# A change to a kernel

A Trainium2 kernel in raw Bass. Each change is traced through the code before it is run; then its result is given, and at the end why.

## The inputs

From the reference program:

~~~python
kernel_name = 'mk_seq_preln_d2_jaxref_r8_4ccac1'
~~~

The reference program's inputs, by name, type and shape:

~~~text
L0_attn_x: float32 [4, 1024, 128]
L0_attn_cpe1_w: float32 [128, 1, 3]
L0_attn_cpe1_b: float32 [128]
L0_attn_norm1_g: float32 [128]
L0_attn_norm1_b: float32 [128]
L0_attn_in_w: float32 [128, 128]
L0_attn_in_b: float32 [128]
L0_attn_actp_w: float32 [128, 128]
L0_attn_actp_b: float32 [128]
L0_attn_dwc_w: float32 [128, 1, 3]
L0_attn_dwc_b: float32 [128]
L0_attn_qk_w: float32 [128, 256]
L0_attn_qk_b: float32 [256]
L0_attn_lepe_w: float32 [128, 1, 3]
L0_attn_lepe_b: float32 [128]
L0_attn_out_w: float32 [128, 128]
L0_attn_out_b: float32 [128]
L0_attn_cpe2_w: float32 [128, 1, 3]
L0_attn_cpe2_b: float32 [128]
L0_attn_norm2_g: float32 [128]
L0_attn_norm2_b: float32 [128]
L0_attn_fc1_w: float32 [128, 512]
L0_attn_fc1_b: float32 [512]
L0_attn_fc2_w: float32 [512, 128]
L0_attn_fc2_b: float32 [128]
L0_ffn_centroids: float32 [64, 128]
L0_ffn_expert_biases: float32 [64]
L0_ffn_Ws_up: float32 [128, 64]
L0_ffn_Ws_down: float32 [64, 128]
L0_ffn_W_up: float32 [64, 128, 64]
L0_ffn_W_down: float32 [64, 64, 128]
L1_attn_Wq: float32 [128, 128]
L1_attn_Wk: float32 [128, 128]
L1_attn_Wv: float32 [128, 128]
L1_attn_Wo: float32 [128, 128]
L1_attn_bo: float32 [128]
L1_ffn_centroids: float32 [8, 128]
L1_ffn_ln_g: float32 [128]
L1_ffn_ln_b: float32 [128]
L1_ffn_w1: float32 [8, 128, 512]
L1_ffn_b1: float32 [8, 512]
L1_ffn_w2: float32 [8, 512, 128]
L1_ffn_b2: float32 [8, 128]
~~~

## The kernel

This version passes the check below. Parts that the changes do not touch are left out, as marked.

~~~python
import math
from contextlib import ExitStack
import concourse.bass as bass
import numpy as np
from concourse import mybir
from concourse.alu_op_type import AluOpType as ALU
ACT = mybir.ActivationFunctionType
AX = mybir.AxisListType
F32 = mybir.dt.float32
BF16 = mybir.dt.bfloat16
P = 128
BATCH, SEQ, CH = 4, 1024, 128
TILES = SEQ // P
EPS = 1e-5
HEADS, HEAD = 16, 8
BANK = 512
HALVES = SEQ // BANK
HID = 4 * CH
# ... lines 19 to 21 left out
class Signal:
    live = []
    def __init__(self, ctx, nc, name, per=1):
        self.sem = nc.alloc_semaphore(name)
        Signal.live.append(self.sem)
        self.per = per
    def at(self, turn, k=1):
        return turn * self.per + k
# ... lines 30 to 35 left out
    for sem in Signal.live:
        nc.release_semaphore(sem)
    Signal.live.clear()
class Norm:
    def __init__(self, ctx, nc, name, buffers, per):
        self.summed = Signal(ctx, nc, name + "_summed", per)
        self.centered = Signal(ctx, nc, name + "_centered", per)
        self.squared = Signal(ctx, nc, name + "_squared", per)
        self.varied = Signal(ctx, nc, name + "_varied", per)
        self.logged = Signal(ctx, nc, name + "_logged", per)
        self.rooted = Signal(ctx, nc, name + "_rooted", per)
        self.scaled = Signal(ctx, nc, name + "_scaled", per)
        self.sums, self.cent, self.sq, self.var, self.log, self.rstd, self.eps = buffers
    def center(self, nc, dve, t, k, x):
        nc.vector.reduce_sum(self.sums[:, :], x, axis=AX.X).then_inc(self.summed.sem, 1)
        dve.wait_ge(self.summed.sem, self.summed.at(t, k))
        nc.vector.scalar_tensor_tensor(
            out=self.cent[:, :, :], in0=self.sums[:, :].unsqueeze(2).broadcast_to([P, TILES, CH]),
            scalar=-1.0 / CH, in1=x, op0=ALU.mult, op1=ALU.add).then_inc(self.centered.sem, 1)
# ... lines 55 to 60 left out
    def root(self, nc, act, t, k, load=True):
# ... lines 62 to 64 left out
        nc.scalar.activation(self.log[:, :], self.var[:, :], ACT.Ln, bias=self.eps[:, 0:1],
                             scale=1.0 / CH).then_inc(self.logged.sem, 1)
        act.wait_ge(self.logged.sem, self.logged.at(t, k))
        nc.scalar.activation(self.rstd[:, :], self.log[:, :], ACT.Exp, scale=-0.5).then_inc(self.rooted.sem, 1)
    def scale(self, nc, dve, t, k, out):
        dve.wait_ge(self.rooted.sem, self.rooted.at(t, k))
        nc.vector.tensor_tensor(out, self.cent[:, :, :], self.rstd[:, :].unsqueeze(2).broadcast_to([P, TILES, CH]),
                                ALU.mult).then_inc(self.scaled.sem, 1)
VECS, MATS1, MATS2, MATS3, MATS4 = {}, {}, {}, {}, {}
for table, items in (
# ... lines 75 to 78 left out
    (MATS1, [("ident", P), ("rope", P), ("rope_t", P), ("block", P), ("block16", HEADS),
             ("actp_w", CH), ("in_w", CH), ("qk_w", 2 * CH), ("out_w", CH), ("fc1_w", HID), ("fc2_w", HID)]),
    (MATS2, [("cent", E0), ("bias", E0), ("shared_up", F0), ("shared_down", CH),
             ("up", E0 * F0), ("down", E0 * F0)]),
    (MATS3, [("wq", CH), ("wk", CH), ("wv", CH), ("wo", CH), ("spread", CH), ("bo", CH)]),
    (MATS4, [("cent1", 8), ("ones", P), ("same", P), ("before", P), ("copies", 16), ("offsets", 8)]),
):
    at = 0
# ... lines 87 to 93 left out
def mat(tensor, table, name, k=0, width=None, rows=P):
    a, b = table[name]
    if width is not None:
        a, b = a + k * width, a + (k + 1) * width
    return tensor[0:rows, a:b]
def linear_attention_block(nc, x, vecs, m1, eps):
    with ExitStack() as ctx:
        def sb(name, shape, dt=F32):
            return ctx.enter_context(nc.sbuf_tensor(name, shape, dt))
        def sig(name, per=1):
            return Signal(ctx, nc, name, per)
# ... lines 105 to 109 left out
        buffers = (sb("la_sums", [P, TILES]), sb("la_cent", [P, TILES, CH]), sb("la_sq", [P, TILES, CH]),
                   sb("la_var", [P, TILES]), sb("la_log", [P, TILES]), sb("la_rstd", [P, TILES]), eps)
        ln = Norm(ctx, nc, "la_ln", buffers, 3)
        y_tm = sb("la_y", [P, TILES, CH])
# ... lines 114 to 124 left out
        k_tm, v_tm = sb("la_ktm", [P, TILES, CH]), sb("la_vtm", [P, TILES, CH])
        ksum, kmean = sb("la_ksum", [P, 1]), sb("la_kmean", [P, HEADS])
        kv = [sb(f"la_kv{n}", [P, P]) for n in range(3)]
        den, z = sb("la_den", [P, TILES * HEADS]), sb("la_z", [P, TILES * HEADS])
        z_wide = sb("la_zw", [P, TILES * HEADS, HEAD])
# ... lines 130 to 148 left out
        with nc.Block() as block:
            @block.tensor
            def _(pe):
                with pe.Fori(0, BATCH) as b:
                    def transposes(out_tm, src, done):
                        for t in range(TILES):
                            last = nc.tensor.transpose(out_tm[:, t, :], src[:, t, :] if len(src.shape) == 3
                                                       else src[:, t * P:(t + 1) * P], ident)
# ... lines 157 to 172 left out
                    for n, dst in enumerate((psA, psB)):
                        product(dst, mat(m1, MATS1, "qk_w", n, CH), v_pad[:, 1:SEQ + 1], qk_mm)
# ... lines 175 to 184 left out
                    for n, name in enumerate(("rope_t", "rope")):
# ... lines 186 to 189 left out
                    for t in range(TILES):
                        last = nc.tensor.matmul(psC[:, t * HEADS:(t + 1) * HEADS], q_cm[:, t * P:(t + 1) * P],
# ... lines 192 to 205 left out
                    for n in range(HALVES):
                        cols = slice(n * BANK, (n + 1) * BANK)
# ... lines 208 to 212 left out
                        for k in range(HIDS):
                            pe.wait_ge(fc1_ready.sem, fc1_ready.at(b, n * HIDS + k + 1))
                            last = nc.tensor.matmul(ps[:, n, :], mat(m1, MATS1, "fc2_w", k, CH), hidden[:, k, :],
# ... lines 216 to 221 left out
            def _(act):
                with act.Fori(0, BATCH) as b:
                    def func(out, src, f, done, **more):
                        nc.scalar.activation(out, src, f, **more).then_inc(done.sem, 1)
# ... lines 226 to 235 left out
                    for n, (src, e, r) in enumerate(((psA, e_q, r_q), (psB, e_k, r_k))):
                        act.wait_ge(qk_mm.sem, qk_mm.at(b, n + 1))
                        func(e[:, :], src, ACT.Exp, qk_parts, bias=vec(vecs, "qk_b", n))
                        func(r[:, :], src, ACT.Relu, qk_parts, bias=vec(vecs, "qk_b", n))
# ... lines 240 to 252 left out
            def _(dve):
                for n, pad in enumerate((u_pad, x2_pad, xi_pad, v_pad)):
                    nc.vector.memset(pad[:, 0:1], 0.0).then_inc(edges.sem, 1)
                    nc.vector.memset(pad[:, SEQ + 1:SEQ + 2], 0.0).then_inc(edges.sem, 1)
                for n, name in enumerate(("cpe1_w", "cpe2_w")):
# ... lines 258 to 260 left out
                with dve.Fori(0, BATCH) as b:
# ... lines 262 to 290 left out
                    for n, (e, r, out) in enumerate(((e_q, r_q, q_cm), (e_k, r_k, k_cm))):
# ... lines 292 to 298 left out
                    nc.vector.tensor_scalar(kmean[:, :], mat(m1, MATS1, "block16"), ksum[:, 0:1], 1.0 / SEQ,
# ... lines 300 to 308 left out
                    link(nc.vector.tensor_scalar(den[:, :], psC[:, 0:TILES * HEADS], 1e-6, None, ALU.add))
                    link(nc.vector.reciprocal(z[:, :], den[:, :]))
                    nc.vector.tensor_copy(z_wide[:, :, :], z[:, :].unsqueeze(2).broadcast_to([P, TILES * HEADS, HEAD])
# ... lines 312 to 341 left out
def expert_mixture_block(nc, x, m2, pick, ident_b, m1, eps):
    UNITS = PAIRS + 1
    ALL = HALVES * UNITS
    with ExitStack() as ctx:
        def sb(name, shape, dt=F32):
            return ctx.enter_context(nc.sbuf_tensor(name, shape, dt))
        def sig(name, per=1):
            return Signal(ctx, nc, name, per)
# ... lines 350 to 356 left out
        buffers = (sb("mx_sums", [P, TILES]), sb("mx_cent", [P, TILES, CH]), sb("mx_sq", [P, TILES, CH]),
                   sb("mx_var", [P, TILES]), sb("mx_log", [P, TILES]), sb("mx_rstd", [P, TILES]), eps)
        ln = Norm(ctx, nc, "mx_ln", buffers, 1)
        y_tm = sb("mx_y", [P, TILES, CH])
# ... lines 361 to 379 left out
        with nc.Block() as block:
            @block.tensor
            def _(pe):
                with pe.Fori(0, BATCH) as b:
# ... lines 384 to 393 left out
                    for t in range(TILES):
                        cols = slice(t * P, (t + 1) * P)
# ... lines 396 to 400 left out
                    for n in range(ALL + 1):
                        if n < ALL:
                            half, j = divmod(n, UNITS)
                            cols = slice(half * BANK, (half + 1) * BANK)
# ... lines 405 to 418 left out
                        if n:
                            half, j = divmod(n - 1, UNITS)
                            pe.wait_ge(hw_ready.sem, hw_ready.at(b, n))
                            if j == 0:
                                nc.tensor.matmul(ps[:, half, :], mat(m2, MATS2, "shared_down", rows=F0),
                                                 hw[0:F0, (n - 1) % 3, :], start=True, stop=False
                                                 ).then_inc(down_mm.sem, 1)
                            else:
                                nc.tensor.matmul(ps[:, half, :], mat(m2, MATS2, "down", j - 1, CH),
# ... lines 428 to 435 left out
            def _(act):
                with act.Fori(0, BATCH) as b:
# ... lines 438 to 443 left out
                    for n in range(ALL):
                        half, j = divmod(n, UNITS)
                        rows = P if j else F0
                        act.wait_ge(up_mm.sem, up_mm.at(b, n + 1))
                        if n >= 3:
                            act.wait_ge(hw_ready.sem, hw_ready.at(b, n - 2))
                        nc.scalar.activation(h[0:rows, n % 3, :], ps[0:rows, 2 + n % 2, :], ACT.Silu
                                             ).then_inc(silu_ready.sem, 1)
                        if j == UNITS - 1:
                            act.wait_ge(down_mm.sem, down_mm.at(b, n + 1))
                            nc.scalar.activation(out_cm[:, half * BANK:(half + 1) * BANK], ps[:, half, :], ACT.Copy
                                                 ).then_inc(out_ready.sem, 1)
            @block.vector
            def _(dve):
                with dve.Fori(0, BATCH) as b:
                    made = [0]
                    def link(ins):
                        made[0] += 1
                        ins.then_inc(chain.sem, 1)
                        dve.wait_ge(chain.sem, chain.at(b, made[0]))
                    x_b = x[:, bass.ds(b * TILES, TILES), :]
                    ln.center(nc, dve, b, 1, x_b)
                    ln.variance(nc, dve, b, 1)
                    ln.scale(nc, dve, b, 1, y_tm[:, :, :])
                    dve.wait_ge(aff_mm.sem, aff_mm.at(b))
                    dve.wait_ge(sig_ready.sem, sig_ready.at(b))
                    link(nc.vector.tensor_tensor(biased[:, :, :], aff_ps,
                                                 mat(m2, MATS2, "bias").unsqueeze(1).broadcast_to([P, TILES, E0]),
                                                 ALU.add))
                    nc.vector.memset(held[:, :], 0.0)
                    for t in range(TILES):
                        nc.vector.max(best[:, t, :], biased[:, t, :]).then_inc(best_ready.sem, 1)
                    dve.wait_ge(best_ready.sem, best_ready.at(b, TILES))
                    nc.vector.memset(held[:, :], 0.0).then_inc(kept_ready.sem, 1)
                    for t in range(TILES):
                        nc.vector.match_replace(kept[:, t, :], best[:, t, :], biased[:, t, :], -3.0e38
                                                ).then_inc(kept_ready.sem, 1)
                    dve.wait_ge(kept_ready.sem, kept_ready.at(b, TILES + 1))
                    link(nc.vector.tensor_tensor(rest[:, :, :], kept[:, :, :], biased[:, :, :], ALU.not_equal))
                    link(nc.vector.tensor_tensor(rest[:, :, :], rest[:, :, :], sigm[:, :, :], ALU.mult))
                    link(nc.vector.reduce_sum(total[:, :], rest[:, :, :], axis=AX.X))
                    link(nc.vector.tensor_scalar(total[:, :], total[:, :], 1e-8, None, ALU.add))
                    link(nc.vector.reciprocal(inverse[:, :], total[:, :]))
                    link(nc.vector.tensor_tensor(rest[:, :, :], rest[:, :, :],
                                                 inverse[:, :].unsqueeze(2).broadcast_to([P, TILES, E0]), ALU.mult))
                    for part in (hm[:, :, 0, :], hm[:, :, 1, :]):
                        link(nc.vector.tensor_copy(part, rest[:, :, :]))
                        link(nc.vector.tensor_tensor(rest[:, :, :], rest[:, :, :], part, ALU.subtract))
                    nc.vector.tensor_copy(lo[:, :, :], rest[:, :, :]).then_inc(parts_ready.sem, 1)
                    dve.wait_ge(parts_t.sem, parts_t.at(b))
                    link(nc.vector.tensor_copy(hm_cm[:, :], weights_hm_ps))
                    nc.vector.tensor_copy(lo_cm[:, :], weights_lo_ps).then_inc(weights_ready.sem, 1)
                    for n in range(ALL):
                        half, j = divmod(n, UNITS)
                        dve.wait_ge(silu_ready.sem, silu_ready.at(b, n + 1))
                        if n >= 3:
                            dve.wait_ge(down_mm.sem, down_mm.at(b, n - 2))
                        if j == 0:
                            nc.vector.tensor_copy(hw[0:F0, n % 3, :], h[0:F0, n % 3, :]).then_inc(hw_ready.sem, 1)
                        else:
                            dve.wait_ge(pick_mm.sem, pick_mm.at(b, half * PAIRS + j))
                            nc.vector.tensor_tensor(hw[:, n % 3, :], ps[:, 4 + n % 2, :], h[:, n % 3, :], ALU.mult
                                                    ).then_inc(hw_ready.sem, 1)
                    dve.wait_ge(out_t.sem, out_t.at(b))
                    nc.vector.tensor_tensor(x_b, high_tm, x_b, ALU.add).then_inc(x_ready.sem, 1)
                    chain.used = made[0]
        assert chain.used == CHAIN, chain.used
ENTROPY_POLY = (-0.037, 0.481, -2.3, 4.917, -1.791)
PARTS = 3
STACK = PARTS * PARTS * HEAD
ROWS2 = STACK + PARTS
VW = 32
GROUP = 4
UNITS1 = HEADS * TILES
PACKS = [(0,), (1, 7), (2, 6), (3, 5), (4,)]
UNITS2 = HEADS * len(PACKS)
def pieces(pack, edge_of_query):
    out, at = [], 0
    for j in pack:
        q = j * P
        while q < SEQ:
            w = min(SEQ - q, BANK - at % BANK)
            if edge_of_query:
                w = min(w, BANK - q % BANK)
# ... lines 528 to 533 stand in the diff
            return ctx.enter_context(nc.sbuf_tensor(name, shape, dt))
        def sig(name, per=1):
            return Signal(ctx, nc, name, per)
        ps = ctx.enter_context(nc.psum_tensor("sa_ps", [P, 8, BANK], F32))
        def slot(k):
            return ps[:, 2 * k:2 * k + 2, :].rearrange("p a n -> p (a n)")
        def tiles_of(flat):
            return flat.rearrange("p (t c) -> p t c", t=TILES)
        buffers = (sb("sa_sums", [P, TILES]), sb("sa_cent", [P, TILES, CH]), sb("sa_sq", [P, TILES, CH]),
                   sb("sa_var", [P, TILES]), sb("sa_log", [P, TILES]), sb("sa_rstd", [P, TILES]), eps)
        ln = Norm(ctx, nc, "sa_ln", buffers, 1)
        y_tm = sb("sa_y", [P, TILES, CH])
        a_cm = sb("sa_a", [P, SEQ])
        q_cm = sb("sa_q", [P, SEQ])
        left = buffers[2][:, :, :].rearrange("p t c -> p (t c)")
        acc_sb = buffers[1][:, :, :].rearrange("p t c -> p (t c)")
        k_cm = y_tm[:, :, :].rearrange("p t c -> p (t c)")
        att_tm = y_tm[:, :, :].rearrange("p t (h d) -> p t h d", h=HEADS)
        parts = [sb(f"sa_parts{n}", [P, PARTS, SEQ], BF16) for n in range(2)]
        shift_parts = parts[1][0:HEADS, :, :]
        q_stack, k_stack, q2_stack = (sb(f"sa_{n}s", [ROWS2, HEADS, SEQ], BF16) for n in ("q", "k", "q2"))
        values = sb("sa_v", [P, TILES, HEADS, VW])
        nmax, sums, floor, prod = (sb(f"sa_{n}", [P, TILES, HEADS]) for n in ("nmax", "sum", "floor", "prod"))
        ent, poly, beta, log_sum = (sb(f"sa_{n}", [P, TILES, HEADS]) for n in ("ent", "poly", "beta", "lsum"))
        beta_hm, shift_hm = sb("sa_bh", [HEADS, SEQ]), sb("sa_sh", [HEADS, SEQ])
        e, lg = sb("sa_e", [P, 3, SEQ]), sb("sa_lg", [P, 2, SEQ])
        p_t = e
        inv = sb("sa_inv", [P, TILES, GROUP])
        spill = [nc.dram_tensor(f"sa_spill{n}", [PARTS, P, SEQ], BF16).ap() for n in range(3)]
        spill_shift = nc.dram_tensor("sa_spill_shift", [PARTS, HEADS, SEQ], BF16).ap()
# ... lines 564 to 575 stand in the diff
        acc_copied, acc_t, att_ready = sig("sa_acc_c", GROUPS), sig("sa_acc_t", GROUPS), sig("sa_attr", GROUPS)
        att_t, att_copied, o_mm, x_ready = sig("sa_att_t"), sig("sa_att_c"), sig("sa_o"), sig("sa_xr")
        CHAIN = 33
        chain = sig("sa_chain", CHAIN)
        ident = mat(m1, MATS1, "ident")
        mask_q, mask_k = masks[:, 0:P], masks[:, P:2 * P]
        with nc.Block() as block:
            @block.sync
            def _(sp):
                sp.wait_ge(ready.sem, 4)
                with sp.Fori(0, BATCH) as b:
# ... lines 587 to 612 stand in the diff
                with pe.Fori(0, BATCH) as b:
                    pe.wait_ge(ln.scaled.sem, ln.scaled.at(b))
                    for t in range(TILES):
                        last = nc.tensor.transpose(tiles_of(slot(0))[:, t, :], y_tm[:, t, :], ident)
                    last.then_inc(a_t.sem, 1)
                    pe.wait_ge(a_ready.sem, a_ready.at(b))
                    for k, name in enumerate(("wq", "wk")):
                        for n in range(HALVES):
                            cols = slice(n * BANK, (n + 1) * BANK)
                            last = nc.tensor.matmul(slot(1 + k)[:, cols], mat(m3, MATS3, name), a_cm[:, cols],
                                                    start=True, stop=True)
                        last.then_inc(qkv_mm.sem, 1)
                    for t in range(TILES):
                        last = nc.tensor.matmul(tiles_of(slot(3))[:, t, :], a_cm[:, t * P:(t + 1) * P],
# ... lines 627 to 635 stand in the diff
                        keys = (i + 1) * P
                        for c in range(0, keys, BANK):
                            w = min(BANK, keys - c)
                            own = i * P < c + w
                            last = nc.tensor.matmul(out[:, c:c + w], q_stack[0:STACK, h, i * P:(i + 1) * P],
                                                    k_stack[0:STACK, h, c:c + w], start=True, stop=not own)
                        last = nc.tensor.matmul(out[:, i * P:keys], ident_b[:, :], mask_q, start=False, stop=True)
                        last.then_inc(s_mm.sem, 1)
                    pe.wait_ge(beta_ready.sem, beta_ready.at(b))
                    for n, src in enumerate((nmax, beta)):
                        for t in range(TILES):
                            last = nc.tensor.transpose(slot(n)[0:HEADS, t * P:(t + 1) * P], src[:, t, :], ident)
                        last.then_inc(beta_t.sem, 1)
                    pe.wait_ge(beta_copied.sem, beta_copied.at(b, 2))
                    for n in range(HALVES):
                        cols = slice(n * BANK, (n + 1) * BANK)
                        last = nc.tensor.matmul(slot(2)[:, cols], mat(m3, MATS3, "spread", rows=HEADS),
# ... lines 653 to 663 stand in the diff
                                own = q == j * P
                                last = nc.tensor.matmul(out[:, at:at + w], k_stack[:, h, j * P:(j + 1) * P],
                                                        q2_stack[:, h, q:q + w], start=True, stop=not own)
                                if own:
                                    last = nc.tensor.matmul(out[:, at:at + P], ident_b[:, :], mask_k,
                                                            start=False, stop=True)
                            last.then_inc(s2_mm.sem, 1)
                        if v:
                            h, s = divmod(v - 1, len(PACKS))
                            g, rows = h // GROUP, slice(h % GROUP * VW, h % GROUP * VW + VW)
                            if s == 0 and h % GROUP == 0 and g:
                                pe.wait_ge(att_ready.sem, att_ready.at(b, g))
                            pe.wait_ge(exp2_ready.sem, exp2_ready.at(b, v))
                            for j, at, q, w in pieces(PACKS[s], True):
                                last = nc.tensor.matmul(slot(3)[rows, q:q + w], values[:, j, h, :],
                                                        p_t[:, (v - 1) % 3, at:at + w], start=(j == 0),
                                                        stop=(s == len(PACKS) - 1), skip_group_check=True)
                            last.then_inc(pv_mm.sem, 1)
                            if s == len(PACKS) - 1 and h % GROUP == GROUP - 1:
                                pe.wait_ge(acc_copied.sem, acc_copied.at(b, g + 1))
                                for t in range(TILES):
                                    last = nc.tensor.transpose(tiles_of(slot(3))[:, t, :], acc_sb[:, t * P:(t + 1) * P],
                                                               ident)
                                last.then_inc(acc_t.sem, 1)
                    pe.wait_ge(att_ready.sem, att_ready.at(b, GROUPS))
                    for t in range(TILES):
                        last = nc.tensor.transpose(slot(0)[:, t * P:(t + 1) * P],
                                                   att_tm[:, t, :, :].rearrange("p h d -> p (h d)"), ident)
                    last.then_inc(att_t.sem, 1)
                    pe.wait_ge(att_copied.sem, att_copied.at(b))
                    for t in range(TILES):
                        last = nc.tensor.matmul(tiles_of(slot(1))[:, t, :], a_cm[:, t * P:(t + 1) * P],
                                                mat(m3, MATS3, "wo"), start=True, stop=True)
                    last.then_inc(o_mm.sem, 1)
                    pe.wait_ge(x_ready.sem, x_ready.at(b))
            @block.scalar
            def _(act):
                nc.scalar.preload_act_table_set("natural_log_exp_and_others")
                with act.Fori(0, BATCH) as b:
                    ln.square(nc, act, b, 1)
                    ln.root(nc, act, b, 1, load=False)
                    act.wait_ge(a_t.sem, a_t.at(b))
                    nc.scalar.activation(a_cm[:, :], slot(0), ACT.Copy).then_inc(a_ready.sem, 1)
                    for n, (dst, scale) in enumerate(((q_cm[:, :], HEAD ** -0.5), (k_cm, 1.0))):
                        act.wait_ge(qkv_mm.sem, qkv_mm.at(b, n + 1))
                        nc.scalar.activation(dst, slot(1 + n), ACT.Copy, scale=scale).then_inc(qk_ready.sem, 1)
                    act.wait_ge(qkv_mm.sem, qkv_mm.at(b, 3))
                    nc.scalar.activation(values[:, :, :, 0:HEAD],
                                         slot(3).rearrange("p (t h d) -> p t h d", t=TILES, h=HEADS), ACT.Copy
                                         ).then_inc(v_ready.sem, 1)
                    for u in range(UNITS1 + 1):
                        if u < UNITS1:
                            h, i = divmod(u, TILES)
                            act.wait_ge(max_ready.sem, max_ready.at(b, u + 1))
                            if u >= 3:
                                act.wait_ge(prod_ready.sem, prod_ready.at(b, u - 2))
                            nc.scalar.activation(e[:, u % 3, 0:(i + 1) * P], slot(u % 3)[:, 0:(i + 1) * P], ACT.Exp,
                                                 bias=nmax[:, i, h:h + 1], accum_out=sums[:, i, h:h + 1]
                                                 ).then_inc(exp_ready.sem, 1)
                        if u:
                            h, i = divmod(u - 1, TILES)
                            act.wait_ge(floor_ready.sem, floor_ready.at(b, u))
                            nc.scalar.activation(lg[:, (u - 1) % 2, 0:(i + 1) * P], e[:, (u - 1) % 3, 0:(i + 1) * P],
                                                 ACT.Ln, bias=floor[:, i, h:h + 1]).then_inc(log_ready.sem, 1)
                    act.wait_ge(exp_ready.sem, exp_ready.at(b, UNITS1))
                    nc.scalar.activation(log_sum[:, :, :], sums[:, :, :], ACT.Ln).then_inc(lsum_ready.sem, 1)
                    for n, dst in enumerate((shift_hm, beta_hm)):
                        act.wait_ge(beta_t.sem, beta_t.at(b, n + 1))
                        nc.scalar.activation(dst[:, :], slot(n)[0:HEADS, :], ACT.Copy).then_inc(beta_copied.sem, 1)
                    for v in range(UNITS2):
                        h, s = divmod(v, len(PACKS))
                        w = sum(SEQ - j * P for j in PACKS[s])
                        act.wait_ge(s2_mm.sem, s2_mm.at(b, v + 1))
                        if v >= 3:
                            act.wait_ge(pv_mm.sem, pv_mm.at(b, v - 2))
                        nc.scalar.activation(p_t[:, v % 3, 0:w], slot(v % 3)[:, 0:w], ACT.Exp
                                             ).then_inc(exp2_ready.sem, 1)
                    act.wait_ge(att_t.sem, att_t.at(b))
                    nc.scalar.activation(a_cm[:, :], slot(0), ACT.Copy).then_inc(att_copied.sem, 1)
            @block.vector
            def _(dve):
                nc.vector.memset(values[:, :, :, :], 0.0).then_inc(ready.sem, 1)
                nc.vector.memset(k_stack[64:ROWS2, :, :], 1.0).then_inc(ready.sem, 1)
                nc.vector.memset(q2_stack[64:ROWS2, :, :], 0.0).then_inc(ready.sem, 1)
                dve.wait_ge(ready.sem, 3)
                nc.vector.memset(values[:, :, :, HEAD:HEAD + 1], 1.0).then_inc(ready.sem, 1)
                dve.wait_ge(ready.sem, 4)
                with dve.Fori(0, BATCH) as b:
# ... lines 752 to 756 left out
                    def split_up(src, rest, out, done):
                        link(nc.vector.tensor_copy(out[:, 0, :], src))
                        link(nc.vector.tensor_tensor(rest, src, out[:, 0, :], ALU.subtract))
# ... lines 760 to 766 left out
                    for n, src in enumerate((q_cm[:, :], k_cm)):
                        dve.wait_ge(qk_ready.sem, qk_ready.at(b, n + 1))
                        split_up(src, left, parts[n], split)
# ... lines 770 to 807 left out
                    split_up(shift_hm[:, :], left[0:HEADS, :], shift_parts, split2)
                    dve.wait_ge(split2.sem, split2.at(b, 1))
                    dve.wait_ge(beta_wide.sem, beta_wide.at(b))
                    link(nc.vector.tensor_tensor(q_cm[:, :], slot(2), q_cm[:, :], ALU.mult))
                    split_up(q_cm[:, :], left, parts[0], split2)
                    for g in range(GROUPS):
# ... lines 814 to 817 left out
                        link(nc.vector.reciprocal(inv[:, :, :], acc_v[:, :, :, HEAD]))
                        nc.vector.tensor_tensor(att_tm[:, :, g * GROUP:(g + 1) * GROUP, :], acc_v[:, :, :, 0:HEAD],
                                                inv[:, :, :].unsqueeze(3).broadcast_to([P, TILES, GROUP, HEAD]),
                                                ALU.mult).then_inc(att_ready.sem, 1)
                    link(nc.vector.tensor_tensor(x_b, x_b, mat(m3, MATS3, "bo").unsqueeze(1).broadcast_to([P, TILES, CH]),
# ... lines 823 to 828 left out
TOKENS = BATCH * SEQ
# ... lines 830 to 832 left out
SHARE_TILES = SHARE // P
# ... lines 834 to 839 left out
def scores_block(nc, x, feat, norm, scores, vecs, m1, m4, eps):
    with ExitStack() as ctx:
        def sb(name, shape, dt=F32):
            return ctx.enter_context(nc.sbuf_tensor(name, shape, dt))
        def sig(name, per=1):
            return Signal(ctx, nc, name, per)
# ... lines 846 to 849 left out
        buffers = (sb("sc_sums", [P, TILES]), sb("sc_cent", [P, TILES, CH]), sb("sc_sq", [P, TILES, CH]),
                   sb("sc_var", [P, TILES]), sb("sc_log", [P, TILES]), sb("sc_rstd", [P, TILES]), eps)
        ln = Norm(ctx, nc, "sc_ln", buffers, 2)
        y_tm, n_cm, score_sb = sb("sc_y", [P, TILES, CH]), sb("sc_n", [P, SEQ]), sb("sc_s", [E1, SEQ])
# ... lines 854 to 857 left out
        with nc.Block() as block:
# ... lines 859 to 865 left out
            def _(pe):
                with pe.Fori(0, BATCH) as b:
# ... lines 868 to 872 left out
                    for n in range(HALVES):
                        cols = slice(n * BANK, (n + 1) * BANK)
# ... lines 875 to 907 left out
def assignment_block(nc, scores, keys_hi, keys_lo, places, index, m1, m4):
    with ExitStack() as ctx:
        def sb(name, shape, dt=F32):
            return ctx.enter_context(nc.sbuf_tensor(name, shape, dt))
        def sig(name, per=1):
            return Signal(ctx, nc, name, per)
# ... lines 914 to 934 left out
        with nc.Block() as block:
            @block.sync
            def _(sp):
# ... lines 938 to 940 left out
                for dram, part in ((keys_hi, hi16), (keys_lo, lo16)):
                    sp.dma_start(dram.rearrange("e n -> (e n)").rearrange("(p f) -> p f", p=P), part[:, :]
                                 ).then_inc(stored.sem, 16)
                sp.wait_ge(stored.sem, 32)
                for dram, part in ((keys_hi, hi), (keys_lo, lo)):
                    for c in range(COPIES):
                        sp.dma_start(part[c * ROWS:(c + 1) * ROWS, :, :], dram.rearrange("e (r j) -> r e j", r=ROWS)
# ... lines 948 to 953 left out
            def _(pe):
# ... lines 955 to 957 left out
                    nc.tensor.matmul(ps[:, 1, 2:4], mat(m4, MATS4, "before"), two[:, :], start=True, stop=True
                                     ).then_inc(sums_mm.sem, 1)
# ... lines 960 to 968 left out
                rows = TOKENS // P
                nc.tensor.transpose(ps[:, 2, 0:rows], place_rows[:, :], mat(m1, MATS1, "ident", rows=rows)[:, 0:rows]
                                    ).then_inc(place_t.sem, 1)
            @block.vector
            def _(dve):
# ... lines 974 to 995 left out
                with dve.Fori(0, E1 - 1) as e:
# ... lines 997 to 1001 left out
                    def search(v, turn):
# ... lines 1003 to 1006 left out
                        for k, s in enumerate(STEPS):
# ... lines 1008 to 1067 left out
def balanced_experts_block(nc, x, feat, norm, index, routed, answers, w1_in, w2_in, vecs, m1):
    with ExitStack() as ctx:
        def sb(name, shape, dt=F32):
            return ctx.enter_context(nc.sbuf_tensor(name, shape, dt))
        def sig(name, per=1):
            return Signal(ctx, nc, name, per)
        ps = ctx.enter_context(nc.psum_tensor("be_ps", [P, 8, BANK], F32))
        w1, w2 = sb("be_w1", [P, 2, HID1]), sb("be_w2", [P, 2, HID1])
        rows = sb("be_rows", [P, 2, SHARE_TILES, CH])
        h_cm, hidden = sb("be_h", [P, SHARE]), sb("be_hid", [P, HIDS1, SHARE])
        o_cm, o_tm = sb("be_o", [P, SHARE]), sb("be_ot", [P, 2, SHARE_TILES, CH])
        back = sb("be_back", [P, TOKENS // P, CH])
# ... lines 1080 to 1086 left out
        with nc.Block() as block:
# ... lines 1088 to 1098 left out
            def _(sp):
                for e in range(E1):
# ... lines 1101 to 1106 left out
                    sp.dma_start(rows[:, e % 2, :, :], routed_v[e]).then_inc(r_loaded[e % 2].sem, 16)
# ... lines 1108 to 1113 left out
            def _(pe):
                for e in range(E1):
# ... lines 1116 to 1118 left out
                    for t in range(SHARE_TILES):
                        last = nc.tensor.transpose(ps[:, 0, t * P:(t + 1) * P], rows[:, e % 2, t, :], ident)
# ... lines 1121 to 1151 left out
            def _(dve):
                for e in range(E1):
# ... lines 1154 to 1162 left out
                    nc.vector.tensor_copy(o_tm[:, e % 2, :, :], ps[:, 6, :].rearrange("p (t c) -> p t c", c=CH)
# ... lines 1164 to 1169 left out
def program(nc, x_in, vecs_in, m1_in, m2_in, pick_in, m3_in, masks_in, m4_in, w1_in, w2_in, out, phases=4, start=0):
    with ExitStack() as ctx:
        def sb(name, shape, dt=F32):
            return ctx.enter_context(nc.sbuf_tensor(name, shape, dt))
        x = sb("x_res", [P, BATCH * TILES, CH])
        vecs = sb("vecs", [P, VECS["all"][1]])
        m1 = sb("m1", [P, MATS1["all"][1]])
        m3 = sb("m3", [P, MATS3["all"][1]])
# ... lines 1178 to 1184 left out
        with nc.Block() as block:
            @block.sync
            def _(sp):
                sp.dma_start(x[:, :, :], x_view).then_inc(loaded.sem, 16)
                sp.dma_start(m1[:, :], m1_in).then_inc(loaded.sem, 16)
                sp.dma_start(m3[:, :], m3_in).then_inc(loaded.sem, 16)
# ... lines 1191 to 1211 left out
                        sp.wait_ge(loaded2.sem, 32)
                expert_mixture_block(nc, x, m2, pick, ident_b, m1, eps)
        if phases >= 3 and start < 3:
            softmax_attention_block(nc, x, m3, masks, ident_b, m1, eps)
        if phases >= 4:
            scores = nc.dram_tensor("scores", [E1, TOKENS], F32).ap()
            keys_hi = nc.dram_tensor("keys_hi", [E1, TOKENS], mybir.dt.uint16).ap()
            keys_lo = nc.dram_tensor("keys_lo", [E1, TOKENS], mybir.dt.uint16).ap()
            places = nc.dram_tensor("places", [TOKENS], F32).ap()
            routed = nc.dram_tensor("routed", [TOKENS, CH], F32).ap()
            answers = nc.dram_tensor("answers", [TOKENS, CH], F32).ap()
            feat, norm = sb("feat", [P, TOKENS // P, CH]), sb("norm", [P, TOKENS // P, CH])
            index = sb("index", [P, TOKENS // P], mybir.dt.uint32)
            m4 = sb("m4", [P, MATS4["all"][1]])
            with nc.Block() as block:
                @block.sync
                def _(sp):
                    m4_loaded = Signal(ctx, nc, "m4_loaded")
                    sp.dma_start(m4[:, :], m4_in).then_inc(m4_loaded.sem, 16)
                    sp.wait_ge(m4_loaded.sem, 16)
            scores_block(nc, x, feat, norm, scores, vecs, m1, m4, eps)
            assignment_block(nc, scores, keys_hi, keys_lo, places, index, m1, m4)
            balanced_experts_block(nc, x, feat, norm, index, routed, answers, w1_in, w2_in, vecs, m1)
        stored = Signal(ctx, nc, "stored")
        with nc.Block() as block:
            @block.sync
            def _(sp):
                sp.dma_start(out.rearrange("b (t p) c -> p (b t) c", p=P), x[:, :, :]).then_inc(stored.sem, 16)
                sp.wait_ge(stored.sem, 16)
def constants():
    eye = np.eye(P, dtype=np.float32)
    pairs = CH // 2
    theta = (np.float32(1.0) / np.float32(10000.0) ** (np.arange(pairs, dtype=np.float32) / np.float32(pairs))).astype(np.float32)
    cos, sin = np.cos(theta), np.sin(theta)
    rope = np.zeros((P, P), np.float32)
    i = np.arange(pairs)
    rope[2 * i, 2 * i], rope[2 * i, 2 * i + 1] = cos, -sin
    rope[2 * i + 1, 2 * i], rope[2 * i + 1, 2 * i + 1] = sin, cos
    head = np.arange(P) // HEAD
    block = (head[:, None] == head[None, :]).astype(np.float32)
    block16 = (head[:, None] == np.arange(HEADS)[None, :]).astype(np.float32)
    expert = np.arange(P)[:, None, None] % E0
    owner = 2 * np.arange(PAIRS)[None, :, None] + np.arange(P)[None, None, :] // F0
    pick = (expert == owner).reshape(P, PAIRS * P).astype(mybir.dt.np(BF16))
    later = np.arange(P)[None, :] > np.arange(P)[:, None]
    masks = (np.concatenate([later, later.T], axis=1) * -3.0e38).astype(mybir.dt.np(BF16))
    copy, row = np.arange(P) // ROWS, np.arange(P) % ROWS
    same = copy[:, None] == copy[None, :]
    before = same & (row[:, None] < row[None, :])
    copies = copy[:, None] == np.arange(COPIES)[None, :]
    offsets = [scale * (copy * s - sum(STEPS[:k])) for scale in (HALF_KEY, 1.0) for k, s in enumerate(STEPS)]
    extra = {"ones": np.ones((P, P), np.float32), "same": same.astype(np.float32), "before": before.astype(np.float32),
             "copies": copies.astype(np.float32), "offsets": np.stack(offsets, 1).astype(np.float32)}
    return {**extra, "masks": masks, "pick": pick, "ident": eye, "rope": rope, "rope_t": np.ascontiguousarray(rope.T), "block": block, "block16": block16}
def layouts(inputs):
    a = {k: np.asarray(v) for k, v in inputs.items()}
    L = "L0_attn_"
    def columns(v, k):
        return np.ascontiguousarray(v.reshape(k, P).T)
    parts = []
    for n in VECS:
        if n == "all":
            continue
        if n in ("cpe1_w", "dwc_w", "lepe_w", "cpe2_w"):
            parts.append(a[L + n].reshape(P, 3))
        elif n in ("ln_g", "ln_b"):
            parts.append(columns(a["L1_ffn_" + n], 1))
        elif n in ("b1", "b2"):
            v = a["L1_ffn_" + n]
            parts.append(columns(v, v.size // P))
        else:
            v = a[L + n]
            parts.append(columns(v, v.size // P))
    vecs = np.concatenate(parts, axis=1)
    c = constants()
    m1 = np.concatenate([c["ident"], c["rope"], c["rope_t"], c["block"], c["block16"], a[L + "actp_w"], a[L + "in_w"],
                         a[L + "qk_w"], a[L + "out_w"], a[L + "fc1_w"],
                         a[L + "fc2_w"].reshape(HIDS, P, CH).transpose(1, 0, 2).reshape(P, HID)], axis=1)
    L = "L0_ffn_"
    shared_down = np.concatenate([a[L + "Ws_down"]] * 2, axis=0)
# ... lines 1292 to 1301 stand in the diff
            "m4_in": np.concatenate([a["L1_ffn_centroids"].T, c["ones"], c["same"], c["before"], c["copies"],
                                     c["offsets"]], axis=1),
            "w1_in": a["L1_ffn_w1"],
            "w2_in": np.ascontiguousarray(a["L1_ffn_w2"].reshape(E1, HIDS1, P, CH).transpose(0, 2, 1, 3)
                                          ).reshape(E1, P, HID1)}
def kernel(**inputs):
    import concourse.bacc as bacc
    from concourse.bass_utils import run_bass_kernel_spmd
    nc = bacc.Bacc("TRN2", target_bir_lowering=False, num_devices=1)
    arrays = {name: np.ascontiguousarray(a) for name, a in layouts(inputs).items()}
    args = [nc.dram_tensor(name, a.shape, mybir.dt.from_np(a.dtype), kind="ExternalInput").ap()
            for name, a in arrays.items()]
    out = nc.dram_tensor("x_out", (BATCH, SEQ, CH), F32, kind="ExternalOutput").ap()
    program(nc, *args, out)
    r = run_bass_kernel_spmd(nc, [arrays], core_ids=[0])
    return r.results[0]["x_out"]
~~~

## The check

Each version is built for the chip and then run in the instruction-level simulator with its race detector on. The run must end, and the outputs must be finite and agree with the reference within bounds. A version can fail by a data race, a semaphore race, a deadlock, NaN or inf, wrong values, a read of memory that it has not written, or a refusal by the build. The simulator fills memory that was never written with NaN and refuses most reads of bytes that still belong to an earlier tile.

## Change 1, to the kernel above

~~~diff
--- before.py
+++ after.py
@@ -528,6 +528,14 @@
             out.append((j, at, q, w))
             at, q = at + w, q + w
     return out
+CHUNKS = [slice(0, 2), slice(2, HEADS)]
+def stack_rows(stack, a, heads):
+    return stack[a * PARTS * HEAD:(a + 1) * PARTS * HEAD, heads, :].rearrange("r h n -> r (h n)")
+def query_part(spill, a, heads):
+    part = spill[a:a + 1].rearrange("c (d h) n -> c d h n", d=HEAD)[:, :, heads, :].rearrange("c d h n -> c d (h n)")
+    return part.broadcast_to([PARTS, HEAD, (heads.stop - heads.start) * SEQ])
+def key_parts(spill, a, heads):
+    return spill.rearrange("c (d h) n -> (c d) h n", d=HEAD)[:, heads, :].rearrange("r h n -> r (h n)")
 def softmax_attention_block(nc, x, m3, masks, ident_b, m1, eps):
     with ExitStack() as ctx:
         def sb(name, shape, dt=F32):
@@ -564,12 +572,13 @@
         ready = sig("sa_const")
         a_t, a_ready, qkv_mm, qk_ready, v_ready = sig("sa_at"), sig("sa_ar"), sig("sa_qkv", 3), sig("sa_qkr", 2), sig("sa_vr")
         split = sig("sa_split", 2)
-        spilled, stacked = sig("sa_spd", 32), sig("sa_std", 16 * 18)
+        spilled, stacked = sig("sa_spd", 32), [sig(f"sa_std{n}", 16 * 2 * PARTS) for n in range(len(CHUNKS))]
         s_mm, max_ready, exp_ready = sig("sa_smm", UNITS1), sig("sa_mx", UNITS1), sig("sa_ex", UNITS1)
         floor_ready, log_ready, prod_ready = sig("sa_fl", UNITS1), sig("sa_lgr", UNITS1), sig("sa_pr", UNITS1)
         lsum_ready, beta_ready, beta_t = sig("sa_lsr"), sig("sa_br"), sig("sa_bt", 2)
         beta_copied, beta_wide = sig("sa_bc", 2), sig("sa_bw")
-        split2, spilled2, stacked2 = sig("sa_split2", 2), sig("sa_spd2", 32), sig("sa_std2", 16 * 12)
+        split2, spilled2 = sig("sa_split2", 2), sig("sa_spd2", 32)
+        stacked2 = [sig(f"sa_std2{n}", 16 * (PARTS + 1)) for n in range(len(CHUNKS))]
         s2_mm, exp2_ready, pv_mm = sig("sa_s2"), sig("sa_e2"), sig("sa_pv")
         s2_mm.per = exp2_ready.per = pv_mm.per = UNITS2
         GROUPS = HEADS // GROUP
@@ -587,26 +596,23 @@
                     for n in range(2):
                         sp.wait_ge(split.sem, split.at(b, n + 1))
                         sp.dma_start(spill[n].rearrange("a p n -> p a n"), parts[n][:, :, :]).then_inc(spilled.sem, 16)
-                    for n, stack in enumerate((q_stack, k_stack)):
-                        if n == 0:
-                            sp.wait_ge(spilled.sem, spilled.at(b, 32))
-                        for a in range(PARTS):
-                            for c in range(PARTS):
-                                r = (a * PARTS + c) * HEAD
-                                src = spill[n][a if n == 0 else c].rearrange("(h d) n -> d h n", d=HEAD)
-                                sp.dma_start(stack[r:r + HEAD, :, :], src).then_inc(stacked.sem, 16)
+                    sp.wait_ge(spilled.sem, spilled.at(b, 32))
+                    for chunk, heads in enumerate(CHUNKS):
+                        for stack, parts_of, src in ((q_stack, query_part, spill[0]), (k_stack, key_parts, spill[1])):
+                            for a in range(PARTS):
+                                sp.dma_start(stack_rows(stack, a, heads), parts_of(src, a, heads)
+                                             ).then_inc(stacked[chunk].sem, 16)
                     sp.wait_ge(split2.sem, split2.at(b, 1))
                     sp.dma_start(spill_shift.rearrange("a h n -> h a n"), shift_parts).then_inc(spilled2.sem, 16)
                     sp.wait_ge(split2.sem, split2.at(b, 2))
                     sp.dma_start(spill[2].rearrange("a p n -> p a n"), parts[0][:, :, :]).then_inc(spilled2.sem, 16)
                     sp.wait_ge(spilled2.sem, spilled2.at(b, 32))
-                    for a in range(PARTS):
-                        for c in range(PARTS):
-                            r = (a * PARTS + c) * HEAD
-                            sp.dma_start(q2_stack[r:r + HEAD, :, :], spill[2][a].rearrange("(h d) n -> d h n", d=HEAD)
-                                         ).then_inc(stacked2.sem, 16)
-                        sp.dma_start(q2_stack[STACK + a:STACK + a + 1, :, :], spill_shift[a:a + 1, :, :]
-                                     ).then_inc(stacked2.sem, 16)
+                    for chunk, heads in enumerate(CHUNKS):
+                        sp.dma_start(q2_stack[STACK:ROWS2, heads, :], spill_shift[:, heads, :]
+                                     ).then_inc(stacked2[chunk].sem, 16)
+                        for a in range(PARTS):
+                            sp.dma_start(stack_rows(q2_stack, a, heads), query_part(spill[2], a, heads)
+                                         ).then_inc(stacked2[chunk].sem, 16)
             @block.tensor
             def _(pe):
                 pe.wait_ge(ready.sem, 4)
@@ -627,9 +633,11 @@
                                                 mat(m3, MATS3, "wv"), start=True, stop=True)
                     last.then_inc(qkv_mm.sem, 1)
                     pe.wait_ge(qk_ready.sem, qk_ready.at(b, 2))
-                    pe.wait_ge(stacked.sem, stacked.at(b, 16 * 18))
                     for u in range(UNITS1):
                         h, i = divmod(u, TILES)
+                        for n, heads in enumerate(CHUNKS):
+                            if i == 0 and h == heads.start:
+                                pe.wait_ge(stacked[n].sem, stacked[n].at(b, stacked[n].per))
                         out = slot(u % 3)
                         if u >= 3:
                             pe.wait_ge(exp_ready.sem, exp_ready.at(b, u - 2))
@@ -653,11 +661,13 @@
                                                 beta_hm[:, cols], start=True, stop=True)
                     last.then_inc(beta_wide.sem, 1)
                     pe.wait_ge(split2.sem, split2.at(b, 2))
-                    pe.wait_ge(stacked2.sem, stacked2.at(b, 16 * 12))
                     for v in range(UNITS2 + 1):
                         if v < UNITS2:
                             h, s = divmod(v, len(PACKS))
                             out = slot(v % 3)
+                            for n, heads in enumerate(CHUNKS):
+                                if s == 0 and h == heads.start:
+                                    pe.wait_ge(stacked2[n].sem, stacked2[n].at(b, stacked2[n].per))
                             if v >= 3:
                                 pe.wait_ge(exp2_ready.sem, exp2_ready.at(b, v - 2))
                             for j, at, q, w in pieces(PACKS[s], False):
@@ -1292,10 +1302,11 @@
     m2 = np.concatenate([a[L + "centroids"].T, np.broadcast_to(a[L + "expert_biases"], (P, E0)), a[L + "Ws_up"],
                          shared_down, a[L + "W_up"].transpose(1, 0, 2).reshape(P, E0 * F0),
                          a[L + "W_down"].reshape(PAIRS, P, CH).transpose(1, 0, 2).reshape(P, PAIRS * CH)], axis=1)
+    by_dim = np.arange(CH).reshape(HEADS, HEAD).T.reshape(-1)
     spread = np.zeros((P, P), np.float32)
-    spread[0:HEADS] = c["block16"].T
+    spread[0:HEADS] = c["block16"].T[:, by_dim]
     L = "L1_attn_"
-    m3 = np.concatenate([a[L + "Wq"].T, a[L + "Wk"].T, a[L + "Wv"].T, a[L + "Wo"].T, spread,
+    m3 = np.concatenate([a[L + "Wq"].T[:, by_dim], a[L + "Wk"].T[:, by_dim], a[L + "Wv"].T, a[L + "Wo"].T, spread,
                          np.broadcast_to(a[L + "bo"], (P, CH))], axis=1)
     return {"x_in": a["L0_attn_x"], "vecs_in": vecs, "m1_in": m1, "m2_in": m2, "pick_in": c["pick"],
             "m3_in": m3, "masks_in": c["masks"],
~~~

### Trace

1. Hunks in order.
 - Helpers: `CHUNKS` splits 16 heads into 0:2 and 2:16. `stack_rows`, `query_part` and `key_parts` build DMA patterns over the stacks and `spill`.
 - Signals: `stacked` becomes two semaphores with per = 96, and `stacked2` two with per = 64.
 - SP: 18 stacking DMAs become 12 per batch and 12 become 8, with a new channel order `(d h)`.
 - PE, score loop: one wait of 16*18 becomes a wait at h = 0 and at h = 2.
 - PE, second loop: likewise for `stacked2`.
 - Host: `by_dim` permutes the columns of Wq, Wk and `spread`.

2. Row meaning of the stacks. The old row was `r = (a * PARTS + c) * HEAD` plus d, with query part a and key part c. The new destination is rows 24a to 24a+23. `query_part(spill, a, ...)` takes part a as [1,128,1024], views it as [1,8,16,1024], slices the heads, merges them and repeats the leading dim 3 times, so row c*8+d gets query part a, dim d. `key_parts` has c stride 131072 and d stride 16384 elements; 8*16384 = 131072, so `(c d)` is one uniform step over 24 rows, and row c*8+d gets key part c, dim d. For a = 0, 1, 2 the rows are 0–23, 24–47 and 48–71. This equals the old product table and covers all of `STACK` = 72.

3. Channel order. `np.arange(CH).reshape(HEADS, HEAD).T.reshape(-1)` puts h*8+d at position d*16+h. Columns of Wq.T and Wk.T so permuted give q_cm and k_cm partition d*16+h, which is `(d h)` with d = 8 slowest. Spot check: position 17 is d = 1, h = 1, source channel 9, which is head 1, dim 1. `Wv` and `Wo` stay head-major, and `values` is read as `(t h d)`, so no permutation is due there.

4. Does beta still multiply the right channels? `slot(2)` comes from `spread` with `beta_hm`, whose rows are natural heads. `c["block16"].T[:, by_dim]` sets column d*16+h on row h, so partition d*16+h receives beta of head h and multiplies q_cm of the same head. Consistent. Part splitting is elementwise and indifferent to the order.

5. Shapes and legality of the patterns. Chunk 0: the destination is [24, 2048] and the query source [3,8,2048]; chunk 1: [24, 14336] and [3,8,14336]. Element counts agree: 49152 and 344064. The ranks differ, 2 against 3. Is that refused? The destination keeps its partitions in one dim 0, as the Trainium skill's DMA page demands of an SBUF-side pattern; splitting it into (c d) would break that rule. The skill also allows a source to repeat. Whether the builder insists on equal shapes is not stated; row-major traversal of both gives the mapping of step 2. This remains the open risk. Key DMAs have equal shapes. Runs are 4096 or 28672 bytes, and 24 rows give few descriptors.

6. Shift rows. `q2_stack[STACK:ROWS2, heads, :]` is [3, nh, 1024] and `spill_shift[:, heads, :]` is [3, nh, 1024]. Rows 72–74 get parts 0–2, as before. Matching rows of `k_stack` hold 1.0 from the memset of 64:75, and the new key DMAs stop at row 71, so the ones survive. SP passes `sp.wait_ge(ready.sem, 4)` before any stacking, so the memsets precede the overwrites of rows 64–71.

7. Semaphore counts. Per chunk, 2 stacks times 3 parts is 6 DMAs of 16 = 96 = `16 * 2 * PARTS`. For `stacked2`: 1 shift plus 3 = 4 DMAs, 64 = `16 * (PARTS + 1)`. The waits use `at(b, per)`: 96 for b = 0, 192 for b = 1, 384 for b = 3. Can a later DMA meet an earlier wait? Chunk 1 increments another semaphore, and batch b+1 cannot add to chunk 0 before `split` of b+1, which follows PE's QK projection of b+1 and hence PE's wait for b. Each wait needs all increments issued so far on that semaphore.

8. Reads against chunk 1 in flight. PE at u = 0..15 (h = 0, 1) reads q_stack and k_stack heads 0 and 1; chunk 1 writes heads 2–15. In each partition these are bytes 0–4095 against 4096–32767, disjoint. At u = 16, h = 2, i = 0, PE waits `stacked[1]`; u = 127 follows it. Second loop: v = 0..9 read q2 heads 0 and 1; v = 10 has h = 2, s = 0 and waits. The `s == 0` and `i == 0` conditions each fire once per chunk.

9. Waits lost with the old block. The stacked-all wait also ordered reuse of `spill` and `parts`. `shift_parts` overwrites parts[1], which the spill DMA read: that DMA counts into `spilled`, SP waits 32 before issuing chunk 0, and PE's 96 follows. DVE's shift work comes from `beta_t`, after all score matmuls, so it is ordered. parts[0] likewise. `spill[0:2]` is rewritten in b+1 after `split`; chunk 1 reads finished before PE's h = 2 matmuls of b, and PE's program then crosses `x_ready`. `spill[2]` and `spill_shift` are read by chunk 1 of `stacked2`, waited at v = 10, before anything of b+1. SP itself reads `spill` only after `spilled` or `spilled2` reaches its full 32.

10. Overwrite of stacks in b+1. New q_stack DMAs follow `split` of b+1, which follows `qk_ready` and `qkv_mm` of b+1. PE issued these after waiting `x_ready` of b, which comes behind the whole attention chain, including pv, whose exp inputs need every s2 matmul. Earlier q_stack reads likewise ended before the exp and beta path. No overlap.

11. Names. `sa_std0`, `sa_std1`, `sa_std20`, `sa_std21` are distinct. The inner `n` and `heads` in PE shadow nothing read later in those loops. No printed line still uses `stacked.sem`; lines 770–807 are left out and are not guessed at.

12. Weighing. Values, counts and orders close. The riskiest new access is the broadcast query DMA; element order is closed by `stack_rows` against `broadcast_to([PARTS, HEAD, ...])`, and only the rank difference is left unstated. The riskiest overlap, PE against chunk 1, is closed by `if i == 0 and h == heads.start`. The forecast is a pass, with a build refusal as the main alternative.

Verdict before the run: it passes the check (chance of passing: 77 in 100).

### Result

The version passed the check.

## Why change 1 passed

A near version was refused by the build:

~~~text
AssertionError: Cannot rearrange SBTensorHandle or PSumTensorHandle across different partitions
  line 1225, in program: softmax_attention_block(nc, x, m3, masks, ident_b, m1, eps)
  line 591, in softmax_attention_block: @block.sync
  line 601, in _: sp.dma_start(stack_rows(q_stack, a, heads), part_rows(spill[0], a, heads)
  line 534, in stack_rows: return rows.rearrange("(c d) h n -> c d h n", d=HEAD)
~~~

From that version to this one:

~~~diff
--- before.py
+++ after.py
@@ -531,9 +531,10 @@
 CHUNKS = [slice(0, 2), slice(2, HEADS)]
 def stack_rows(stack, a, heads):
-    rows = stack[a * PARTS * HEAD:(a + 1) * PARTS * HEAD, heads, :]
-    return rows.rearrange("(c d) h n -> c d h n", d=HEAD)
-def part_rows(spill, a, heads):
-    rows = spill.rearrange("c (h d) n -> c d h n", d=HEAD)[:, :, heads, :]
-    return rows if a is None else rows[a:a + 1].broadcast_to([PARTS, HEAD, heads.stop - heads.start, SEQ])
+    return stack[a * PARTS * HEAD:(a + 1) * PARTS * HEAD, heads, :].rearrange("r h n -> r (h n)")
+def query_part(spill, a, heads):
+    part = spill[a:a + 1].rearrange("c (d h) n -> c d h n", d=HEAD)[:, :, heads, :].rearrange("c d h n -> c d (h n)")
+    return part.broadcast_to([PARTS, HEAD, (heads.stop - heads.start) * SEQ])
+def key_parts(spill, a, heads):
+    return spill.rearrange("c (d h) n -> (c d) h n", d=HEAD)[:, heads, :].rearrange("r h n -> r (h n)")
 def softmax_attention_block(nc, x, m3, masks, ident_b, m1, eps):
     with ExitStack() as ctx:
@@ -598,9 +599,8 @@
                     sp.wait_ge(spilled.sem, spilled.at(b, 32))
                     for chunk, heads in enumerate(CHUNKS):
-                        for a in range(PARTS):
-                            sp.dma_start(stack_rows(q_stack, a, heads), part_rows(spill[0], a, heads)
-                                         ).then_inc(stacked[chunk].sem, 16)
-                            sp.dma_start(stack_rows(k_stack, a, heads), part_rows(spill[1], None, heads)
-                                         ).then_inc(stacked[chunk].sem, 16)
+                        for stack, parts_of, src in ((q_stack, query_part, spill[0]), (k_stack, key_parts, spill[1])):
+                            for a in range(PARTS):
+                                sp.dma_start(stack_rows(stack, a, heads), parts_of(src, a, heads)
+                                             ).then_inc(stacked[chunk].sem, 16)
                     sp.wait_ge(split2.sem, split2.at(b, 1))
                     sp.dma_start(spill_shift.rearrange("a h n -> h a n"), shift_parts).then_inc(spilled2.sem, 16)
@@ -612,5 +612,5 @@
                                      ).then_inc(stacked2[chunk].sem, 16)
                         for a in range(PARTS):
-                            sp.dma_start(stack_rows(q2_stack, a, heads), part_rows(spill[2], a, heads)
+                            sp.dma_start(stack_rows(q2_stack, a, heads), query_part(spill[2], a, heads)
                                          ).then_inc(stacked2[chunk].sem, 16)
             @block.tensor
@@ -1303,8 +1303,9 @@
                          shared_down, a[L + "W_up"].transpose(1, 0, 2).reshape(P, E0 * F0),
                          a[L + "W_down"].reshape(PAIRS, P, CH).transpose(1, 0, 2).reshape(P, PAIRS * CH)], axis=1)
+    by_dim = np.arange(CH).reshape(HEADS, HEAD).T.reshape(-1)
     spread = np.zeros((P, P), np.float32)
-    spread[0:HEADS] = c["block16"].T
+    spread[0:HEADS] = c["block16"].T[:, by_dim]
     L = "L1_attn_"
-    m3 = np.concatenate([a[L + "Wq"].T, a[L + "Wk"].T, a[L + "Wv"].T, a[L + "Wo"].T, spread,
+    m3 = np.concatenate([a[L + "Wq"].T[:, by_dim], a[L + "Wk"].T[:, by_dim], a[L + "Wv"].T, a[L + "Wo"].T, spread,
                          np.broadcast_to(a[L + "bo"], (P, CH))], axis=1)
     return {"x_in": a["L0_attn_x"], "vecs_in": vecs, "m1_in": m1, "m2_in": m2, "pick_in": c["pick"],
~~~

The easiest place to break was the SBUF side of the merged stacking DMA. One DMA now fills 24 partitions, where the old one filled 8. `stack_rows` keeps those partitions as a single leading dim and merges only free dims: `.rearrange("r h n -> r (h n)")`.

The near version wrote `rows.rearrange("(c d) h n -> c d h n", d=HEAD)` on the SBUF stack. That splits the partition dim in two, and the build refused it: "Cannot rearrange SBTensorHandle or PSumTensorHandle across different partitions". The rule comes from the message. The Trainium skill's DMA page gives a matching reason: the partition is taken from dim 0 only, and later steps run inside that partition's row.

With the destination unsplit, the part structure sits on the DRAM side. `query_part` repeats one part with `broadcast_to([PARTS, HEAD, ...])`; `key_parts` merges `(c d)`. That merge has one uniform step only if d is slower than h: 8 * 16384 = 131072 elements, the stride of c. Hence `(d h)`, and `by_dim` on Wq, Wk and `spread` in the host layout. Row c*8+d then gets query part a against key part c.

The split into chunks holds because the waits on `stacked[n]` and `stacked2[n]` stand at each chunk's first head.

The trace in hindsight. Step 5 decided it: the destination keeps "its partitions in one dim 0", while steps 2 to 4 close the order of values. Step 7 is too broad in "192 for b = 1, 384 for b = 3" as `at(b, per)` values: with per = 96 these hold for `stacked` alone; `stacked2` has per = 64, so its waits are 64, 128 and 256. Step 5's doubt about rank 2 against rank 3 was left to unstated builder behaviour; the pass settles that the build accepts it. Step 11 set aside left-out lines for remaining uses of `stacked.sem`; the pass settles that too. Nothing was run on a chip.

To carry over. When several DMAs are merged into one that spans more SBUF partitions, check that the SBUF pattern keeps its partitions in one unsplit leading dim, and that the DRAM side alone supplies the regrouping in the same row-major order, with host layouts permuted to match.
